# A change to a kernel

A Trainium2 kernel in raw Bass. Each change is traced through the code before it is run; then its result is given, and at the end why.

## The inputs

From the reference program:

~~~python
kernel_name = 'mk_perceiver_d1_seqx_r8_8704a6'
~~~

The reference program's inputs, by name, type and shape:

~~~text
x: float32 [1, 64, 256]
ctx_2048: float32 [1, 6272, 256]
L0_xattn_Wq: float32 [256, 256]
L0_xattn_Wk: float32 [256, 256]
L0_xattn_Wv: float32 [256, 256]
L0_attn_wq_codes: float32 [256, 2048]
L0_attn_wq_scales: float32 [8, 2048]
L0_attn_bq: float32 [2048]
L0_attn_wk_codes: float32 [256, 2048]
L0_attn_wk_scales: float32 [8, 2048]
L0_attn_bk: float32 [2048]
L0_attn_wv_codes: float32 [256, 2048]
L0_attn_wv_scales: float32 [8, 2048]
L0_attn_bv: float32 [2048]
L0_attn_wo_codes: float32 [2048, 256]
L0_attn_wo_scales: float32 [64, 256]
L0_attn_bo: float32 [256]
L0_ffn_gate_w: float32 [8, 256]
L0_ffn_gate_bias: float32 [8]
L0_ffn_shared_gw: float32 [704, 256]
L0_ffn_shared_dw: float32 [256, 352]
L0_ffn_up_w: float32 [8, 352, 256]
L0_ffn_down_w: float32 [8, 256, 176]
~~~

## The kernel

This version passes the check below. Parts that the changes do not touch are left out, as marked.

~~~python
from contextlib import ExitStack
import concourse.bass as bass
from concourse import mybir
F32 = mybir.dt.float32
F32R = mybir.dt.float32r
F16 = mybir.dt.float16
U32 = mybir.dt.uint32
ACT = mybir.ActivationFunctionType
ALU = mybir.AluOpType
AX_X = mybir.AxisListType.X
P = 128
N = 64
D = 256
DC = D // P
M = 6272
T = M // P
XH, XD = 32, 8
PAIRS = XH // 2
TERMS = 3
ROWS = TERMS * XD
RT = P // 2
PR = 2 * ROWS
KC = PAIRS * RT // P
VW = 2 * XD + 1
CT = 32
# ... lines 26 to 33 stand in the diff
RING = 2
NSL = DC * FEAT // WS
NB = D // QB
NQKV = 3 * NSL
# ... lines 38 to 43 stand in the diff
LOOP0 = 1 - PV
ITERS = (T - PROJ - 1 - LOOP0) // U
# ... lines 46 to 49 left out
class Tile:
# ... lines 51 to 58 left out
    def count(self, per=1, plus=0):
        at = per * self.c + plus
# ... lines 61 to 75 left out
        body(Tile(None, c))
def wait(engine, semaphore, count):
# ... lines 78 to 84 stand in the diff
        def sem(name):
            return stack.enter_context(nc.semaphore(name))
        once = {}
        def ready(name):
            if name not in once:
                once[name] = sem(name)
# ... lines 91 to 97 stand in the diff
        wq_sb = sb("wq_sb", [P, DC, D])
        wkv_f = sb("wkv_f", [P, DC, 2 * D])
        wkv_hi = sb("wkv_hi", [P, DC, 2 * D], F32R)
        wkv_lo = sb("wkv_lo", [P, DC, 2 * D], F32R)
        w_all = sb("w_all", [P, 4 * NSL, WS])
        s_ring = sb("s_ring", [P, RING, WS])
# ... lines 104 to 114 stand in the diff
        k_sq = sb("k_sq", [P, 2, D])
        k_ss = sb("k_ss", [P, 2, XH])
# ... lines 117 to 119 left out
        k12 = sb("k12", [P, 4, PAIRS, RT], F16)
        v_flat = sb("v_flat", [P, 8 * PAIRS * VW])
        v_sb = v_flat[:].rearrange("p (s r v) -> p s r v", s=8, r=PAIRS)
        kT = sb("kT", [P, 4, KC, P], F16)
# ... lines 124 to 135 stand in the diff
        mv = sb("mv", [N, 2])
        rs = sb("rs", [N, 4])
        q_f = sb("q_f", [N, D])
        q_sq = sb("q_sq", [N, D])
        q_ss = sb("q_ss", [N, 3, XH])
        q_n = sb("q_n", [N, D])
        q_room = sb("q_room", [N, PAIRS, RT], F16)
        o_sb = sb("o_sb", [P, CG * P])
        o_den = sb("o_den", [N, 2, PAIRS])
# ... lines 145 to 180 stand in the diff
        ln_done, r_done, kn_done = sem("ln_done"), sem("r_done"), sem("kn_done")
        k1_done, k2_done, v_done = sem("k1_done"), sem("k2_done"), sem("v_done")
        keys_in = [sem(f"keys_in{k}") for k in range(4)]
        scores_mm, exp_done, pv_done = sem("scores_mm"), sem("exp_done"), sem("pv_done")
# ... lines 185 to 198 stand in the diff
        def key_part(tile, a):
            return key_parts(tile)[:, :, :, a, :]
        block = stack.enter_context(nc.Block())
        @block.sync
        def _(sp):
            sp.dma_start(x_sb[:], x).then_inc(ready("x_in"), 16)
            sp.dma_start(wkv_f[:], xwkv).then_inc(ready("wkv_in"), 16)
            def load(t):
                if t >= 4:
                    sp.wait_ge(ctx_hi_done, t - 3)
                    sp.wait_ge(ctx_lo_done, t - 3)
                sp.dma_start(ctx_f[:, t % 4], ctx_t[t]).then_inc(ctx_in[t % 4], 16)
            def turn(t):
                sp.wait_ge(k2_done, t + 1)
                if t >= 4:
                    sp.wait_ge(scores_mm, 2 * t - 6)
                rows = k12[:, t % 4].rearrange("p r w -> p (r w)")
                sp.dma_start_transpose(kT[:, t % 4], rows).then_inc(keys_in[t % 4], 16)
            def load_codes(u):
                sp.dma_start(w_all[:, u], codes[:, u]).then_inc(codes_in[u % RING], 16)
            def load_scales(u):
                sp.wait_ge(ring_free[u % RING], u // RING + 1)
                if u < NQKV:
                    sp.dma_start(s_ring[:, u % RING, 0:512], scales[u].unsqueeze(0).to_broadcast(
                        [P // NB, NB, 512])).then_inc(scales_in[u % RING], 16)
# ... lines 224 to 237 stand in the diff
            for t in range(2, T + LAG):
                if t >= LAG:
                    turn(t - LAG)
                if t < T:
# ... lines 242 to 245 left out
                if 0 <= u < UNITS and piece == 1:
                    load_scales(u)
# ... lines 248 to 259 stand in the diff
            pool.memset(q_room[:, :, PR:RT], 0.0).then_inc(ready("pads"), 1)
            pool.memset(k12[:, :, :, PR:RT], 0.0).then_inc(ready("pads"), 1)
            pool.memset(zeros[:], 0.0).then_inc(ready("zeros"), 1)
# ... lines 263 to 265 left out
            def dequantise(u):
# ... lines 267 to 273 left out
                nc.gpsimd.tensor_tensor(w, w, s, ALU.mult).then_inc(ring_free[u % RING], 1)
            for c in range(FIRST, LAST + 1):
                t = Tile(None, c)
                split, keys = t.ahead(PROJ + 1), t.ahead(TR)
                if split.exists():
                    wait(pool, ctx_hi_done, split.count(plus=1))
                    nc.gpsimd.tensor_tensor(ctx_lo[:, split.slot(2)], ctx_f[:, split.slot(4)],
                                            ctx_hi[:, split.slot(2)].bitcast(F32),
                                            ALU.subtract).then_inc(ctx_lo_done, 1)
                if keys.exists():
                    wait(pool, k1_done, keys.count(plus=1))
                    nc.gpsimd.tensor_tensor(
                        key_part(keys, 2),
                        k_n[:, keys.slot(2)].rearrange("p (r h d) -> p r h d", h=2, d=XD),
                        key_part(keys, 0), ALU.subtract).then_inc(k2_done, 1)
# ... lines 289 to 297 left out
        def _(act):
# ... lines 299 to 304 left out
            def queries_copied():
                act.wait_ge(ready("q_mm"), 1)
                nc.scalar.activation(q_f[:], ps[0:N, 0, 0:D], ACT.Copy).then_inc(ready("q_copied"), 1)
            def queries_rms():
                act.wait_ge(ready("q_ss"), 1)
                nc.scalar.activation(q_ss[:, 1], q_ss[:, 0], ACT.Ln, bias=eps_rms[0:N],
                                     scale=1.0 / XD).then_inc(ready("q_ln"), 1)
                act.wait_ge(ready("q_ln"), 1)
                nc.scalar.activation(q_ss[:, 2], q_ss[:, 1], ACT.Exp, scale=-0.5).then_inc(ready("q_r"), 1)
            def exps(t, half):
                wait(act, scores_mm, t.count(2, half + 1))
                wait(act, pv_done, t.count(2, half - 3))
                nc.scalar.activation(probs[:, t.slot(2), half], ps_scores[half].rearrange("p b n -> p (b n)"),
                                     ACT.Exp).then_inc(exp_done, 1)
            def step(t):
# ... lines 320 to 322 left out
                if r.exists():
# ... lines 324 to 326 left out
                    nc.scalar.activation(k_sq[:, a], ps_kv[a][:, 0:D], ACT.Square).then_inc(sq_done, 1)
                if t.exists():
                    exps(t, 1)
                if r.exists():
                    wait(act, ss_done, r.count(plus=1))
                    nc.scalar.activation(k_ln[:, a], k_ss[:, a], ACT.Ln, bias=eps_rms[:],
                                         scale=1.0 / XD).then_inc(ln_done, 1)
                    wait(act, ln_done, r.count(plus=1))
                    wait(act, kn_done, r.count(plus=-1))
# ... lines 336 to 363 stand in the diff
            dve.wait_ge(st, 1)
            nc.vector.bn_aggr(mv[:], bn[:]).then_inc(st, 1)
            dve.wait_ge(st, 2)
            newton = ready(name + "_newton")
            nc.vector.tensor_scalar(rs[:, 2:3], mv[:, 1:2], LN_EPS, None, ALU.add).then_inc(newton, 1)
            dve.wait_ge(newton, 1)
            dve.wait_ge(ready(name + "_r"), 1)
            nc.vector.tensor_scalar(rs[:, 3:4], rs[:, 2:3], rs[:, 1:2], rs[:, 1:2], ALU.mult,
                                    ALU.mult).then_inc(newton, 1)
            dve.wait_ge(newton, 2)
            nc.vector.tensor_scalar(rs[:, 2:3], rs[:, 3:4], -0.5, 1.5, ALU.mult, ALU.add).then_inc(newton, 1)
            dve.wait_ge(newton, 3)
            nc.vector.tensor_scalar(rs[:, 3:4], rs[:, 2:3], rs[:, 1:2], None, ALU.mult).then_inc(newton, 1)
            dve.wait_ge(newton, 4)
            nc.vector.tensor_scalar(h_sb[:].rearrange("p (c r b) -> p b c r", c=DC, b=NB),
                                    src.rearrange("p (b c r) -> p b c r", b=NB, c=DC), mv[:, 0:1], rs[:, 3:4],
                                    ALU.subtract, ALU.mult).then_inc(ready(name + "_h"), 1)
        @block.vector
        def _(dve):
# ... lines 383 to 387 left out
            nc.vector.tensor_copy(ident16[:], ident[:]).then_inc(ready("ident16"), 1)
            dve.wait_ge(ready("wkv_in"), 16)
            nc.vector.tensor_copy(wkv_hi[:], wkv_f[:]).then_inc(ready("wkv_hi"), 1)
# ... lines 391 to 423 left out
            def step(t):
# ... lines 425 to 442 left out
                if r.exists():
# ... lines 444 to 446 left out
                    nc.vector.tensor_tensor(
                        kn, ps_kv[r.slot(2)][:, 0:D].rearrange("p (h d) -> p h d", d=XD),
                        k_r[:, r.slot(2)].unsqueeze(2).to_broadcast([P, XH, XD]), ALU.mult).then_inc(kn_done, 1)
# ... lines 450 to 453 left out
                    pairs = k_n[:, r.slot(2)].rearrange("p (r h d) -> p r h d", h=2, d=XD)
# ... lines 455 to 457 left out
            dve.wait_ge(pv_done, 2 * T)
            nc.vector.tensor_copy(o_sb[:], ps_o).then_inc(ready("o_sb"), 1)
            dve.wait_ge(ready("oT_cross"), 1)
            nc.vector.reciprocal(o_den[:], ps_oT[:, :, :, VW - 1]).then_inc(ready("o_den"), 1)
            dve.wait_ge(ready("o_den"), 1)
            for h in range(2):
                nc.vector.tensor_tensor(
                    o_cat[:, :, h, :], ps_oT[:, h, :, h * XD:(h + 1) * XD],
                    o_den[:, h].unsqueeze(2).to_broadcast([N, PAIRS, XD]), ALU.mult).then_inc(ready("o_cat"), 1)
            dve.wait_ge(ready("o_cat"), 2)
            nc.vector.tensor_tensor(x1[:], x_sb[:], o_cat[:].rearrange("p r h d -> p (r h d)"), ALU.add).then_inc(
                ready("x1"), 1)
            dve.wait_ge(ready("x1"), 1)
            layernorm_dve(dve, "ln2", x1[:])
            dve.wait_ge(ready("small_in"), 4 * 16)
            nc.vector.tensor_tensor(x1b[:], x1[:], bo_sb[:], ALU.add).then_inc(ready("x1b"), 1)
# ... lines 474 to 514 stand in the diff
            nc.vector.tensor_copy(hT[:], ps[:, 5, 0:DC * N].rearrange("p (c n) -> p c n", c=DC)).then_inc(
# ... lines 516 to 518 left out
            def link(i):
                route[0] += 1
                i.then_inc(r, 1)
                dve.wait_ge(r, route[0])
            dve.wait_ge(ready("gate_scores"), 1)
# ... lines 524 to 526 left out
            link(nc.vector.max_index(g_idx[:], g_top[:], g_sel[:]))
            link(nc.vector.tensor_copy(g_idf[:], g_idx[:]))
            link(nc.vector.tensor_scalar(g_m1[:], iota[:], g_idf[:, 0:1], None, ALU.is_equal))
            link(nc.vector.scalar_tensor_tensor(g_m[:], iota[:], g_idf[:, 1:2], g_m1[:], ALU.is_equal, ALU.add))
# ... lines 531 to 559 stand in the diff
                pe.wait_ge(ready(name + "_h"), 1)
                for c in range(DC):
                    last = nc.tensor.transpose(ps[:, 5, c * N:(c + 1) * N], h_sb[:, c * P:(c + 1) * P],
# ... lines 563 to 568 stand in the diff
                return last
            pe.wait_ge(ready("eye_in"), 16)
            transpose_h("ln1")
            pe.wait_ge(ready("zeros"), 1)
# ... lines 573 to 575 left out
            def queries_mm():
                pe.wait_ge(ready("wq_in"), 16)
                contract(ps[0:N, 0, 0:D], lambda c: wq_sb[:, c, :]).then_inc(ready("q_mm"), 1)
            def queries_turned():
# ... lines 580 to 582 left out
                for c in range(KC):
                    last = nc.tensor.transpose(ps[:, 1, :].bitcast(F16)[:, c * N:(c + 1) * N],
                                               flat[:, c * P:(c + 1) * P], ident16[0:N, 0:N])
                last.then_inc(ready("qT_mm"), 1)
                pe.wait_ge(ready("q_blk"), 2)
                pe.wait_ge(ready("v_ones"), 1)
            def scores(t, half):
# ... lines 590 to 592 left out
                for k in range(PAIRS // 2):
                    r = half * PAIRS // 2 + k
                    e, at = k % 2, k // 2 * P
                    rows = slice(e * RT, e * RT + PR)
                    last = nc.tensor.matmul(ps_scores[half][:, e, at:at + P], kT[rows, t.slot(4), r // 2],
# ... lines 598 to 600 left out
            def values(t, half):
# ... lines 602 to 604 left out
                for k in range(PAIRS // 2):
                    r = half * PAIRS // 2 + k
                    j, g = r % CG, r // CG
                    at = k % 2 * 512 + k // 2 * P
                    last = nc.tensor.matmul(ps_o[CT * j:CT * j + VW, g * P:(g + 1) * P], v_sb[:, t.slot(8), r],
                                            probs[:, t.slot(2), half, at:at + P], start=False,
                                            stop=False, skip_group_check=True)
                last.then_inc(pv_done, 1)
            def step(t):
# ... lines 614 to 620 left out
                if kv.exists():
# ... lines 622 to 627 left out
                    for n, (lhs, rhs) in enumerate(terms):
                        last = nc.tensor.matmul(ps_kv[a], lhs, rhs, start=(n == 0), stop=(n == len(terms) - 1))
                    last.then_inc(kv_mm, 1)
            steps(pe, step, {-4: queries_mm, -2: queries_turned})
            pe.wait_ge(ready("o_sb"), 1)
            for h in range(2):
                for g in range(CG):
# ... lines 635 to 729 stand in the diff
           L0_ffn_gate_w, L0_ffn_gate_bias, L0_ffn_shared_gw, L0_ffn_shared_dw, L0_ffn_up_w,
           L0_ffn_down_w):
    import numpy as np
    import concourse.bacc as bacc
    from concourse.bass_utils import run_bass_kernel_spmd
    def rows(w):
        w = np.asarray(w)
        return w.reshape(NB, DC, P // NB, w.shape[1]).transpose(2, 0, 1, 3).reshape(P, DC, w.shape[1])
# ... lines 738 to 745 left out
    codes = [np.stack(codes, axis=2).reshape(P, NQKV, WS)]
    codes.append(np.asarray(L0_attn_wo_codes).reshape(SH, P // QB, QB, D).transpose(2, 1, 0, 3).reshape(P, NSL, WS))
    scales = [np.asarray(c).reshape(NB, NSL, 512).transpose(1, 0, 2)
# ... lines 749 to 755 stand in the diff
        "xwq": rows(np.asarray(L0_xattn_Wq).T),
        "xwkv": wkv.T.reshape(DC, P, 2 * D).transpose(1, 0, 2),
        "codes": np.concatenate(codes, axis=1),
        "scales": np.stack(scales, axis=1).reshape(NQKV, NB, 512),
        "wo_scales": wo_scales.reshape(NSL, P // QB, WS),
        "qkv_bias": np.stack([np.asarray(b).reshape(SH, SD)
                              for b in (L0_attn_bq, L0_attn_bk, v_cols(np.asarray(L0_attn_bv).reshape(1, FEAT)))])
        .transpose(2, 0, 1),
# ... lines 764 to 775 stand in the diff
    nc = bacc.Bacc("TRN2", target_bir_lowering=False, num_devices=1)
    args = [nc.dram_tensor(n, a.shape, mybir.dt.from_np(a.dtype), kind="ExternalInput").ap()
            for n, a in arrays.items()]
    out = nc.dram_tensor("out", (N, D), F32, kind="ExternalOutput").ap()
# ... lines 780 to 782 left out
~~~

## The check

Each version is built for the chip and then run in the instruction-level simulator with its race detector on. The run must end, and the outputs must be finite and agree with the reference within bounds. A version can fail by a data race, a semaphore race, a deadlock, NaN or inf, wrong values, a read of memory that it has not written, or a refusal by the build. The simulator fills memory that was never written with NaN and refuses most reads of bytes that still belong to an earlier tile.

## Change 1, to the kernel above

~~~diff
--- before.py
+++ after.py
@@ -26,8 +26,8 @@
 CG = P // CT
 HALF = N * XH // 2
 SH, SD = 16, 128
-GH = 4
-G = SH // GH
+HJ = SH // 2
+HB = HJ // 2
 FEAT = SH * SD
 QB = 32
 WS = 1024
@@ -38,6 +38,7 @@
 UNITS = 4 * NSL
 E, TOPK, H, HS = 8, 2, 176, 352
 HC = H // 2
+NR = E // 2 + 1
 U = 8
 PROJ, KV, TR, PV = 5, 4, 3, -1
 FIRST, LAST = -(PROJ + 1), T - PV
@@ -78,7 +79,7 @@
     if count is not None:
         engine.wait_ge(semaphore, count)
 def perceiver(nc, x, ctx_t, xwq, xwkv, codes, scales, wo_scales, qkv_bias, bo, gate_w, gate_bias,
-              shared_gw, shared_dw, up_w, down_w, eye, expert_ids, pair_heads, out):
+              up_w, down_w, eye, expert_ids, pair_heads, out):
     with ExitStack() as stack:
         def sb(name, shape, dt=F32):
             return stack.enter_context(nc.sbuf_tensor(name, shape, dt))
@@ -91,7 +92,7 @@
             return once[name]
         ident = sb("ident", [P, P])
         ident16 = sb("ident16", [P, P], F16)
-        iota = sb("iota", [N, E])
+        iota = sb("iota", [P, E])
         eps_ln = sb("eps_ln", [P, 1])
         eps_rms = sb("eps_rms", [P, 1])
         x_sb = sb("x_sb", [N, D])
@@ -104,11 +105,9 @@
         bias_t = sb("bias_t", [SD, 3, SH])
         bo_sb = sb("bo_sb", [N, D])
         gate_sb = sb("gate_sb", [P, DC, E])
-        gb_sb = sb("gb_sb", [N, E])
-        sgw_sb = sb("sgw_sb", [P, DC, 2 * HS])
-        sdw_sb = sb("sdw_sb", [P, 3, D])
-        up_sb = sb("up_sb", [P, DC, E, 2 * H])
-        dn_sb = sb("dn_sb", [HC, E, 2, D])
+        gb_sb = sb("gb_sb", [P, E])
+        up_sb = sb("up_sb", [P, DC, NR, 2, 2 * H])
+        dn_sb = sb("dn_sb", [HC, NR, 2, 2, D])
         ctx_f = sb("ctx_f", [P, 4, DC, P])
         ctx_hi = sb("ctx_hi", [P, 2, DC, P], F32R)
         ctx_lo = sb("ctx_lo", [P, 2, DC, P], F32R)
@@ -124,12 +123,8 @@
         q_blk = sb("q_blk", [P, KC, 2, N], F16)
         blk_mask = sb("blk_mask", [P, 2])
         zeros = sb("zeros", [P, 512], F16)
-        cuts = [0]
-        for size in (2 * HS, 2 * HS, HS, E * H, 2 * E * N, 3 * N):
-            cuts.append(cuts[-1] + size)
-        room = sb("room", [P, cuts[-1]])
+        room = sb("room", [P, 4 * HALF])
         probs = room[:, 0:4 * HALF].rearrange("p (s h n) -> p s h n", s=2, h=2)
-        tok_v = room[0:N, 0:FEAT]
         h_sb = sb("h_sb", [N, D])
         hT = sb("hT", [P, DC, N])
         bn = sb("bn", [N, 6])
@@ -145,36 +140,41 @@
         o_cat = sb("o_cat", [N, PAIRS, 2, XD])
         x1 = sb("x1", [N, D])
         x1b, x2 = q_f, q_sq
-        qT = wkv_f[:].rearrange("p c (h n) -> p (c h) n", n=N)
-        oT = wq_sb[:].rearrange("p c (h n) -> p (c h) n", n=N)
-        kTs = ctx_f[:].rearrange("p s c (h n) -> p (s c h) n", n=N)
-        s_p = k12[0:N].rearrange("p s r w -> p (s r w)").bitcast(F32).rearrange("p (h n) -> p h n", n=N)[:, 0:SH]
-        pT = kT[0:N].rearrange("p s c m -> p (s c m)").bitcast(F32).rearrange("p (h n) -> p h n", n=N)[:, 0:SH]
-        s_max = sb("s_max", [N, SH])
-        s_sum = sb("s_sum", [N, SH])
-        s_inv = sb("s_inv", [N, SH])
-        g_sc = sb("g_sc", [N, E])
-        g_sel = sb("g_sel", [N, E])
-        g_top = sb("g_top", [N, E])
-        g_idx = sb("g_idx", [N, E], U32)
-        g_idf = sb("g_idf", [N, E])
-        g_m1 = sb("g_m1", [N, E])
-        g_m = sb("g_m", [N, E])
-        g_w = sb("g_w", [N, E])
-        g_sum = sb("g_sum", [N, 2])
-        g_we = sb("g_we", [N, E])
-        sig, act_g, h_sh, h_ex, heT, hsT = (room[:, a:b] for a, b in zip(cuts, cuts[1:]))
-        sig = sig[0:N].rearrange("p (s n) -> p s n", s=2)
-        act_g = act_g[0:N].rearrange("p (s n) -> p s n", s=2)
-        h_sh = h_sh[0:N]
-        h_ex = h_ex[0:N].rearrange("p (e n) -> p e n", e=E)
-        heT = heT[0:HC].rearrange("p (k n) -> p k n", n=N)
-        hsT = hsT.rearrange("p (c n) -> p c n", n=N)
+        qk_sb = room[:, 0:FEAT].rearrange("p (w s n) -> p w s n", w=2, s=2)
+        v_tok = room[:, FEAT:FEAT + 1024]
+        pT = room[:, 3072:3584].rearrange("p (i m) -> p i m", m=P)
+        s_p = room[:, 3584:4096].rearrange("p (i b k) -> p i b k", b=2, k=N)
+        qkT = kT[:].rearrange("p s c m -> p (s c m)").bitcast(F32).rearrange(
+            "p (w j b n) -> p w j b n", w=2, j=HJ, b=2)
+        oT = k12[:].rearrange("p s r w -> p (s r w)").bitcast(F32)[:, 0:1024].rearrange(
+            "p (b j n) -> p b j n", b=2, j=HJ)
+        s_max = sb("s_max", [P, 4, 2])
+        s_sum = sb("s_sum", [P, 4, 2])
+        s_inv = sb("s_inv", [P, 4, 2])
+        g_sc = sb("g_sc", [P, E])
+        g_sel = sb("g_sel", [P, E])
+        g_top = sb("g_top", [P, E])
+        g_idx = sb("g_idx", [P, E], U32)
+        g_idf = sb("g_idf", [P, E])
+        g_m1 = sb("g_m1", [P, E])
+        g_m = sb("g_m", [P, E])
+        g_w = sb("g_w", [P, E])
+        g_sum = sb("g_sum", [P, 2])
+        g_we = sb("g_we", [P, E // 2])
+        sig, act_g, hid = (room[:, k * NR * H:(k + 1) * NR * H].rearrange("p (r n) -> p r n", n=H) for k in range(3))
+        heT = room[0:HC, 3 * NR * H:3 * NR * H + 2 * NR * P].rearrange("p (r s m) -> p r s m", r=NR, s=2)
         ps = stack.enter_context(nc.psum_tensor("ps", [P, 8, 512], F32))
         ps_scores = [ps[:, 0:2, :], ps[:, 2:4, :]]
         ps_kv = [ps[:, 4, :], ps[:, 5, :]]
         ps_o = ps[:, 6, :]
         ps_oT = ps[0:N, 0:2, :].rearrange("p s (r v) -> p s r v", v=CT)
+        ps_qk = [[ps[:, 0, :], ps[:, 2, :]], [ps[:, 1, :], ps[:, 3, :]]]
+        ps_qkT = [[ps[:, 6, :], ps[:, 0, :]], [ps[:, 7, :], ps[:, 1, :]]]
+        ps_v = [ps[:, 4, :], ps[:, 5, :]]
+        ps_s = [ps[:, 2 + s, 0:2 * P] for s in range(2)]
+        ps_pT = [ps[:, 6 + s, 0:2 * P] for s in range(2)]
+        ps_oTh = [ps[:, b, :].rearrange("p (j n) -> p j n", n=N) for b in range(2)]
+        ps_wo, ps_down = ps[:, 7, 0:D], ps[:, 6, 0:D]
         ctx_in = [sem(f"ctx_in{k}") for k in range(4)]
         ctx_hi_done, ctx_lo_done = sem("ctx_hi_done"), sem("ctx_lo_done")
         kv_mm, sq_done, ss_done = sem("kv_mm"), sem("sq_done"), sem("ss_done")
@@ -185,14 +185,13 @@
         codes_in = [sem(f"codes_in{k}") for k in range(RING)]
         scales_in = [sem(f"scales_in{k}") for k in range(RING)]
         ring_free = [sem(f"ring_free{k}") for k in range(RING)]
-        qk_mm, v_mm, v_out = sem("qk_mm"), sem("v_mm"), sem("v_out")
-        biased, att_mm, att_max, att_shifted = (
-            sem("biased"), sem("att_mm"), sem("att_max"), sem("att_shifted"))
-        att_exp, att_sum, att_inv, att_p, pT_mm, pT_out = (
-            sem("att_exp"), sem("att_sum"), sem("att_inv"), sem("att_p"), sem("pT_mm"), sem("pT_out"))
-        oT_mm, oT_out = sem("oT_mm"), sem("oT_out")
-        up_mm, sig_done, gs_done, hid_done, hT_mm = (
-            sem("up_mm"), sem("sig_done"), sem("gs_done"), sem("hid_done"), sem("hT_mm"))
+        qk_mm, v_mm, q_out, k_out, v_out = sem("qk_mm"), sem("v_mm"), sem("q_out"), sem("k_out"), sem("v_out")
+        att_qT, att_kT, biased = sem("att_qT"), sem("att_kT"), sem("biased")
+        att_mm, att_max, att_shifted = sem("att_mm"), sem("att_max"), sem("att_shifted")
+        att_exp, att_sum, att_inv, att_p = sem("att_exp"), sem("att_sum"), sem("att_inv"), sem("att_p")
+        pT_mm, pT_out, oT_mm, oT_out = sem("pT_mm"), sem("pT_out"), sem("oT_mm"), sem("oT_out")
+        up_mm, sig_done, gs_done, hid_done, hT_mm, hT_out = (
+            sem("up_mm"), sem("sig_done"), sem("gs_done"), sem("hid_done"), sem("hT_mm"), sem("hT_out"))
         q_parts = q_room[:, :, 0:PR].rearrange("p r (h a d) -> p r h a d", h=2, a=TERMS)
         def key_parts(tile):
             return k12[:, tile.slot(4), :, 0:PR].rearrange("p r (h a d) -> p r h a d", h=2, a=TERMS)
@@ -224,14 +223,11 @@
                 else:
                     sp.dma_start(s_ring[:, u % RING], wo_scales[u - NQKV].unsqueeze(0).to_broadcast(
                         [QB, P // QB, WS])).then_inc(scales_in[u % RING], 16)
-            def load_expert(e):
-                sp.dma_start(up_sb[:, :, e], up_w[:, :, e]).then_inc(ready("experts_in"), 16)
-                sp.dma_start(dn_sb[:, e], down_w[:, e]).then_inc(ready("experts_in"), 16)
+            def load_round(r):
+                sp.dma_start(up_sb[:, :, r], up_w[:, :, r]).then_inc(ready("up_in"), 16)
+                sp.dma_start(dn_sb[:, r], down_w[:, r]).then_inc(ready("down_in"), 16)
             small = ((bias_t[:], qkv_bias), (bo_sb[:], bo.to_broadcast([N, D])), (gate_sb[:], gate_w),
-                     (gb_sb[:], gate_bias.to_broadcast([N, E])))
-            large = ((sgw_sb[:], shared_gw),
-                     (sdw_sb[:, 0:2], shared_dw[0:2 * P].rearrange("(c p) n -> p c n", p=P)),
-                     (sdw_sb[0:HS - 2 * P, 2], shared_dw[2 * P:HS]))
+                     (gb_sb[:], gate_bias.to_broadcast([P, E])))
             for t in range(2):
                 load(t)
             sp.dma_start(wq_sb[:], xwq).then_inc(ready("wq_in"), 16)
@@ -248,12 +244,10 @@
                 if 2 <= t < 2 + len(small):
                     dst, src = small[t - 2]
                     sp.dma_start(dst, src).then_inc(ready("small_in"), 16)
-            for dst, src in large:
-                sp.dma_start(dst, src).then_inc(ready("tail_in"), 16)
-            for e in range(E):
-                load_expert(e)
+            for r in range(NR):
+                load_round(r)
             sp.wait_ge(ready("y"), 1)
-            sp.dma_start(out, x1[:]).then_inc(ready("out_written"), 16)
+            sp.dma_start(out, x_sb[:]).then_inc(ready("out_written"), 16)
             sp.wait_ge(ready("out_written"), 16)
         @block.gpsimd
         def _(pool):
@@ -336,28 +330,34 @@
                     nc.scalar.activation(k_r[:, a], k_ln[:, a], ACT.Exp, scale=-0.5).then_inc(r_done, 1)
             steps(act, step, {-4: queries_copied, -3: queries_rms})
             layernorm_act(act, "ln2")
-            for g in range(G + 1):
-                if g >= 1:
-                    act.wait_ge(pT_mm, g)
-                    nc.scalar.activation(pT[:, (g - 1) * GH:g * GH], ps[0:N, 5, 0:GH * N].rearrange(
-                        "p (h n) -> p h n", n=N), ACT.Copy).then_inc(pT_out, 1)
-                if g < G:
-                    act.wait_ge(v_mm, g + 1)
-                    nc.scalar.activation(tok_v[:, g * 512:(g + 1) * 512], ps[0:N, 2], ACT.Copy).then_inc(v_out, 1)
-                    heads = slice(g * GH, (g + 1) * GH)
-                    act.wait_ge(att_shifted, g + 1)
-                    nc.scalar.activation(s_p[:, heads], s_p[:, heads], ACT.Exp,
-                                         scale=float(SD) ** -0.5).then_inc(att_exp, 1)
+            for s in range(2):
+                act.wait_ge(qk_mm, 2 * s + 1)
+                nc.scalar.activation(qk_sb[:, 0, s], ps_qk[0][s], ACT.Copy).then_inc(q_out, 1)
+                act.wait_ge(qk_mm, 2 * s + 2)
+                nc.scalar.activation(qk_sb[:, 1, s], ps_qk[1][s], ACT.Copy).then_inc(k_out, 1)
+            for s in range(2):
+                pairs = slice(2 * s, 2 * s + 2)
+                act.wait_ge(att_shifted, s + 1)
+                nc.scalar.activation(s_p[:, pairs], s_p[:, pairs], ACT.Exp, scale=float(SD) ** -0.5).then_inc(att_exp, 1)
+                act.wait_ge(v_mm, s + 1)
+                nc.scalar.activation(v_tok[:, s * 512:(s + 1) * 512], ps_v[s], ACT.Copy).then_inc(v_out, 1)
+                act.wait_ge(pT_mm, s + 1)
+                nc.scalar.activation(pT[:, pairs], ps_pT[s].rearrange("p (i m) -> p i m", m=P),
+                                     ACT.Copy).then_inc(pT_out, 1)
             layernorm_act(act, "ln3")
             act.wait_ge(ready("gate_mm"), 1)
-            nc.scalar.activation(g_sc[:], ps[0:N, 6, 0:E], ACT.Sigmoid).then_inc(ready("gate_scores"), 1)
-            for g in range(E + 1):
-                act.wait_ge(up_mm, g + 1)
-                if g >= 2:
-                    act.wait_ge(gs_done, g - 1)
-                w = HS if g == 0 else H
-                nc.scalar.activation(sig[:, g % 2, 0:w], ps[0:N, 1 if g == 0 else 2 + (g - 1) % 4, 0:w],
-                                     ACT.Sigmoid).then_inc(sig_done, 1)
+            nc.scalar.activation(g_sc[:], ps[:, 6, 0:E], ACT.Sigmoid).then_inc(ready("gate_scores"), 1)
+            def hidden_out(r):
+                act.wait_ge(hT_mm, r + 1)
+                nc.scalar.activation(heT[:, r], ps[0:HC, r, 0:2 * P].rearrange("p (s m) -> p s m", s=2),
+                                     ACT.Copy).then_inc(hT_out, 1)
+            for r in range(NR):
+                act.wait_ge(up_mm, r + 1)
+                nc.scalar.activation(sig[:, r], ps[:, r, 0:H], ACT.Sigmoid).then_inc(sig_done, 1)
+                if r >= 2:
+                    hidden_out(r - 2)
+            for r in range(NR - 2, NR):
+                hidden_out(r)
         def layernorm_dve(dve, name, src):
             st = ready(name + "_stats")
             nc.vector.bn_stats(bn[:], src).then_inc(st, 1)
@@ -474,41 +474,53 @@
             dve.wait_ge(ready("ln2_hT_mm"), 1)
             nc.vector.tensor_copy(hT[:], ps[:, 5, 0:DC * N].rearrange("p (c n) -> p c n", c=DC)).then_inc(
                 ready("ln2_hT"), 1)
-            for g in range(G + 1):
-                heads = slice(g * GH, (g + 1) * GH)
-                if g < G:
-                    dve.wait_ge(qk_mm, g + 1)
-                    for w, dst in enumerate((qT, kTs)):
-                        nc.vector.tensor_tensor(
-                            dst[:, heads], ps[:, g % 2, w * GH * N:(w + 1) * GH * N].rearrange(
-                                "p (h n) -> p h n", n=N),
-                            bias_t[:, w, heads].unsqueeze(2).to_broadcast([SD, GH, N]), ALU.add).then_inc(
-                            biased, 1)
-                if g >= 1:
-                    dve.wait_ge(oT_mm, g)
+            def turned(w, s, turned_mm):
+                dve.wait_ge(turned_mm, s + 1)
+                heads = slice(s * HB, (s + 1) * HB)
+                nc.vector.tensor_tensor(
+                    qkT[:, w, heads], ps_qkT[w][s].rearrange("p (j b n) -> p j b n", j=HB, b=2),
+                    bias_t[:, w].rearrange("p (b j) -> p j b", b=2)[:, heads].unsqueeze(3).to_broadcast([SD, HB, 2, N]),
+                    ALU.add).then_inc(biased, 1)
+            def shifted(s):
+                sc = ps_s[s].rearrange("p (i b k) -> p i b k", i=2, b=2)
+                pairs = slice(2 * s, 2 * s + 2)
+                dve.wait_ge(att_mm, s + 1)
+                nc.vector.tensor_reduce(s_max[:, pairs], sc, AX_X, ALU.max).then_inc(att_max, 1)
+                dve.wait_ge(att_max, s + 1)
+                nc.vector.tensor_tensor(s_p[:, pairs], sc, s_max[:, pairs].unsqueeze(3).to_broadcast([P, 2, 2, N]),
+                                        ALU.subtract).then_inc(att_shifted, 1)
+            def normalised(s):
+                pairs = slice(2 * s, 2 * s + 2)
+                dve.wait_ge(att_exp, s + 1)
+                nc.vector.tensor_reduce(s_sum[:, pairs], s_p[:, pairs], AX_X, ALU.add).then_inc(att_sum, 1)
+                dve.wait_ge(att_sum, s + 1)
+                nc.vector.reciprocal(s_inv[:, pairs], s_sum[:, pairs]).then_inc(att_inv, 1)
+                dve.wait_ge(att_inv, s + 1)
+                nc.vector.tensor_tensor(s_p[:, pairs], s_p[:, pairs], s_inv[:, pairs].unsqueeze(3).to_broadcast(
+                    [P, 2, 2, N]), ALU.mult).then_inc(att_p, 1)
+            def values_out(s):
+                heads = slice(s * HB, (s + 1) * HB)
+                dve.wait_ge(oT_mm, s + 1)
+                for b in range(2):
                     nc.vector.tensor_tensor(
-                        oT[:, (g - 1) % 2 * GH:(g - 1) % 2 * GH + GH],
-                        ps[:, 6, 0:GH * N].rearrange("p (h n) -> p h n", n=N),
-                        bias_t[:, 2, (g - 1) * GH:g * GH].unsqueeze(2).to_broadcast([SD, GH, N]),
+                        oT[:, b, heads], ps_oTh[b][:, heads],
+                        bias_t[:, 2, b * HJ + s * HB:b * HJ + (s + 1) * HB].unsqueeze(2).to_broadcast([SD, HB, N]),
                         ALU.add).then_inc(oT_out, 1)
-                if g < G:
-                    sc = ps[0:N, 4, 0:GH * N].rearrange("p (h n) -> p h n", n=N)
-                    dve.wait_ge(att_mm, g + 1)
-                    nc.vector.tensor_reduce(s_max[:, heads], sc, AX_X, ALU.max).then_inc(att_max, 1)
-                    dve.wait_ge(att_max, g + 1)
-                    nc.vector.tensor_tensor(s_p[:, heads], sc, s_max[:, heads].unsqueeze(2).to_broadcast(
-                        [N, GH, N]), ALU.subtract).then_inc(att_shifted, 1)
-                if g < G:
-                    dve.wait_ge(att_exp, g + 1)
-                    nc.vector.tensor_reduce(s_sum[:, heads], s_p[:, heads], AX_X, ALU.add).then_inc(att_sum, 1)
-                    dve.wait_ge(att_sum, g + 1)
-                    nc.vector.reciprocal(s_inv[:, heads], s_sum[:, heads]).then_inc(att_inv, 1)
-                    dve.wait_ge(att_inv, g + 1)
-                    nc.vector.tensor_tensor(s_p[:, heads], s_p[:, heads], s_inv[:, heads].unsqueeze(2)
-                                            .to_broadcast([N, GH, N]), ALU.mult).then_inc(att_p, 1)
+            turned(0, 0, att_qT)
+            turned(1, 0, att_kT)
+            shifted(0)
+            turned(0, 1, att_qT)
+            turned(1, 1, att_kT)
+            normalised(0)
+            shifted(1)
+            normalised(1)
+            values_out(0)
+            values_out(1)
             dve.wait_ge(ready("wo_mm"), 1)
             dve.wait_ge(ready("x1b"), 1)
-            nc.vector.tensor_tensor(x2[:], ps[0:N, 7, 0:D], x1b[:], ALU.add).then_inc(ready("x2"), 1)
+            nc.vector.tensor_tensor(x1[:], ps_wo[0:N], x1b[:], ALU.add).then_inc(ready("x2_half"), 1)
+            dve.wait_ge(ready("x2_half"), 1)
+            nc.vector.tensor_tensor(x2[:], ps_wo[N:P], x1[:], ALU.add).then_inc(ready("x2"), 1)
             dve.wait_ge(ready("x2"), 1)
             layernorm_dve(dve, "ln3", x2[:])
             dve.wait_ge(ready("ln3_hT_mm"), 1)
@@ -531,29 +543,24 @@
             link(nc.vector.tensor_tensor(g_w[:], g_m[:], g_sc[:], ALU.mult))
             link(nc.vector.tensor_reduce(g_sum[:, 0:1], g_w[:], AX_X, ALU.add))
             link(nc.vector.reciprocal(g_sum[:, 1:2], g_sum[:, 0:1]))
-            link(nc.vector.tensor_scalar(g_we[:], g_w[:], g_sum[:, 1:2], None, ALU.mult))
-            for g in range(E + 1):
-                w = HS if g == 0 else H
-                gate = ps[0:N, 1 if g == 0 else 2 + (g - 1) % 4, 0:w]
-                up = ps[0:N, 0, 0:HS] if g == 0 else ps[0:N, 2 + (g - 1) % 4, H:2 * H]
-                dve.wait_ge(sig_done, g + 1)
-                nc.vector.tensor_tensor(act_g[:, g % 2, 0:w], gate, sig[:, g % 2, 0:w], ALU.mult).then_inc(gs_done, 1)
-                dve.wait_ge(gs_done, g + 1)
-                if g == 0:
-                    nc.vector.tensor_tensor(h_sh, up, act_g[:, 0], ALU.mult).then_inc(hid_done, 1)
+            for a in range(2):
+                nc.vector.tensor_scalar(g_we[a * N:(a + 1) * N], g_w[a * N:(a + 1) * N, a * E // 2:(a + 1) * E // 2],
+                                        g_sum[a * N:(a + 1) * N, 1:2], None, ALU.mult).then_inc(ready("weights"), 1)
+            for r in range(NR):
+                gate, up = ps[:, r, 0:H], ps[:, r, H:2 * H]
+                dve.wait_ge(sig_done, r + 1)
+                nc.vector.tensor_tensor(act_g[:, r], gate, sig[:, r], ALU.mult).then_inc(gs_done, 1)
+                dve.wait_ge(gs_done, r + 1)
+                if r == 0:
+                    nc.vector.tensor_tensor(hid[:, r], up, act_g[:, r], ALU.mult).then_inc(hid_done, 1)
+                    dve.wait_ge(ready("weights"), 2)
                 else:
-                    nc.vector.scalar_tensor_tensor(h_ex[:, g - 1], up, g_we[:, g - 1:g], act_g[:, g % 2, 0:w],
+                    nc.vector.scalar_tensor_tensor(hid[:, r], up, g_we[:, r - 1:r], act_g[:, r],
                                                    ALU.mult, ALU.mult).then_inc(hid_done, 1)
-            dve.wait_ge(hT_mm, 1)
-            nc.vector.tensor_copy(hsT[:, 0:2], ps[:, 0, 0:2 * N].rearrange("p (c n) -> p c n", n=N)).then_inc(
-                ready("hsT"), 1)
-            nc.vector.tensor_copy(hsT[0:HS - 2 * P, 2], ps[0:HS - 2 * P, 0, 2 * N:3 * N]).then_inc(ready("hsT"), 1)
-            for b in range(2):
-                dve.wait_ge(hT_mm, b + 2)
-                nc.vector.tensor_copy(heT[:, b * E:(b + 1) * E], ps[0:HC, 6 + b].rearrange(
-                    "p (c n) -> p c n", n=N)).then_inc(ready("heT"), 1)
             dve.wait_ge(ready("down_mm"), 1)
-            nc.vector.tensor_tensor(x1[:], ps[0:N, 1, 0:D], x2[:], ALU.add).then_inc(ready("y"), 1)
+            nc.vector.tensor_tensor(x1[:], ps_down[0:N], x2[:], ALU.add).then_inc(ready("y_half"), 1)
+            dve.wait_ge(ready("y_half"), 1)
+            nc.vector.tensor_tensor(x_sb[:], ps_down[N:P], x1[:], ALU.add).then_inc(ready("y"), 1)
         @block.tensor
         def _(pe):
             def transpose_h(name):
@@ -563,6 +570,9 @@
                                                ident[0:N, 0:N])
                 last.then_inc(ready(name + "_hT_mm"), 1)
                 pe.wait_ge(ready(name + "_hT"), 1)
+            def keep_busy(n):
+                for _ in range(n):
+                    nc.tensor.matmul(ps[:, 3, :], zeros[:, 0:P], zeros[:], start=True, stop=True, skip_group_check=True)
             def contract(dst, rhs, **flags):
                 for c in range(DC):
                     last = nc.tensor.matmul(dst, hT[:, c, :], rhs(c), start=(c == 0), stop=(c == DC - 1))
@@ -635,95 +645,116 @@
                     at = g * P + h * N
                     last = nc.tensor.transpose(ps[0:N, h, g * P:(g + 1) * P], o_sb[:, at:at + N], ident[:])
             last.then_inc(ready("oT_cross"), 1)
+            keep_busy(16)
             transpose_h("ln2")
             for k in range(RING):
                 pe.wait_ge(ring_free[k], UNITS // RING + 1)
+            def project(dst, w, s):
+                for c in range(DC):
+                    for b in range(2):
+                        last = nc.tensor.matmul(dst[b * N:(b + 1) * N], hT[:, c, :],
+                                                w_all[:, 3 * (2 * b + s) + w, c * 512:(c + 1) * 512],
+                                                start=(c == 0), stop=(c == DC - 1), skip_group_check=True)
+                return last
+            def turn_heads(w, s, copied, done):
+                pe.wait_ge(copied, s + 1)
+                for j in range(HB):
+                    last = nc.tensor.transpose(ps_qkT[w][s][:, j * P:(j + 1) * P],
+                                               qk_sb[:, w, s, j * SD:(j + 1) * SD], ident[:])
+                last.then_inc(done, 1)
+            def attend(s):
+                pe.wait_ge(biased, 2 * s + 2)
+                for j in range(s * HB, (s + 1) * HB):
+                    a, i = j % 2, j // 2 % 2
+                    for b in range(2):
+                        at = (2 * i + b) * N
+                        last = nc.tensor.matmul(ps_s[s][a * N:(a + 1) * N, at:at + N], qkT[:, 0, j, b],
+                                                qkT[:, 1, j, b], start=True, stop=True, skip_group_check=True)
+                last.then_inc(att_mm, 1)
+            def turn_probs(s):
+                pe.wait_ge(att_p, s + 1)
+                for i in range(2):
+                    last = nc.tensor.transpose(ps_pT[s][:, i * P:(i + 1) * P],
+                                               s_p[:, 2 * s + i].rearrange("p b k -> p (b k)"), ident[:])
+                last.then_inc(pT_mm, 1)
+            def weigh(s):
+                pe.wait_ge(v_out, s + 1)
+                pe.wait_ge(pT_out, s + 1)
+                for j in range(s * HB, (s + 1) * HB):
+                    a, i = j % 2, j // 2
+                    for b in range(2):
+                        last = nc.tensor.matmul(ps_oTh[b][:, j], v_tok[b * N:(b + 1) * N, j * SD:(j + 1) * SD],
+                                                pT[b * N:(b + 1) * N, i, a * N:(a + 1) * N], start=True, stop=True,
+                                                skip_group_check=True)
+                last.then_inc(oT_mm, 1)
             wo = w_all[:, NQKV:].rearrange("p s (h n) -> p (s h) n", n=D)
-            for g in range(G + 1):
-                if g < G:
-                    if g >= 2:
-                        pe.wait_ge(biased, 2 * (g - 1))
-                    for w in range(2):
-                        for h in range(GH):
-                            for c in range(DC):
-                                at = c * 512 + h * SD
-                                last = nc.tensor.matmul(
-                                    ps[:, g % 2, (w * GH + h) * N:(w * GH + h + 1) * N],
-                                    w_all[:, 3 * g + w, at:at + SD], hT[:, c, :],
-                                    start=(c == 0), stop=(c == DC - 1))
-                    last.then_inc(qk_mm, 1)
-                if g >= 1:
-                    pe.wait_ge(att_p, g)
-                    if g >= 2:
-                        pe.wait_ge(pT_out, g - 1)
-                    for h in range(GH):
-                        last = nc.tensor.transpose(ps[0:N, 5, h * N:(h + 1) * N], s_p[:, (g - 1) * GH + h],
-                                                   ident[0:N, 0:N])
-                    last.then_inc(pT_mm, 1)
-                if g < G:
-                    if g >= 1:
-                        pe.wait_ge(v_out, g)
-                    contract(ps[0:N, 2], lambda c: w_all[:, 3 * g + 2, c * 512:(c + 1) * 512]).then_inc(v_mm, 1)
-                if g >= 1:
-                    pe.wait_ge(v_out, g)
-                    pe.wait_ge(pT_out, g)
-                    if g >= 2:
-                        pe.wait_ge(oT_out, g - 1)
-                    for h in range(GH):
-                        k = (g - 1) * GH + h
-                        last = nc.tensor.matmul(ps[:, 6, h * N:(h + 1) * N], tok_v[:, k * SD:(k + 1) * SD],
-                                                pT[:, k], start=True, stop=True)
-                    last.then_inc(oT_mm, 1)
-                if g < G:
-                    pe.wait_ge(biased, 2 * (g + 1))
-                    if g >= 1:
-                        pe.wait_ge(att_shifted, g)
-                    for h in range(GH):
-                        last = nc.tensor.matmul(ps[0:N, 4, h * N:(h + 1) * N], qT[:, g * GH + h],
-                                                kTs[:, g * GH + h], start=True, stop=True)
-                    last.then_inc(att_mm, 1)
-                if g >= 1:
-                    pe.wait_ge(oT_out, g)
-                    for h in range(GH):
-                        k = (g - 1) * GH + h
-                        last = nc.tensor.matmul(ps[0:N, 7, 0:D], oT[:, (g - 1) % 2 * GH + h], wo[:, k],
-                                                start=(k == 0), stop=(k == SH - 1))
-            last.then_inc(ready("wo_mm"), 1)
-            pe.wait_ge(ready("tail_in"), 3 * 16)
-            pe.wait_ge(ready("experts_in"), 2 * E * 16)
+            def join_heads(s):
+                pe.wait_ge(oT_out, 2 * s + 2)
+                for j in range(s * HB, (s + 1) * HB):
+                    for b in range(2):
+                        last = nc.tensor.matmul(ps_wo[b * N:(b + 1) * N], oT[:, b, j], wo[:, b * HJ + j],
+                                                start=(j == 0), stop=(j == HJ - 1), skip_group_check=True)
+                return last
+            project(ps_qk[0][0], 0, 0).then_inc(qk_mm, 1)
+            project(ps_qk[1][0], 1, 0).then_inc(qk_mm, 1)
+            turn_heads(0, 0, q_out, att_qT)
+            project(ps_qk[0][1], 0, 1).then_inc(qk_mm, 1)
+            turn_heads(1, 0, k_out, att_kT)
+            project(ps_qk[1][1], 1, 1).then_inc(qk_mm, 1)
+            pe.wait_ge(q_out, 2)
+            attend(0)
+            turn_heads(0, 1, q_out, att_qT)
+            turn_heads(1, 1, k_out, att_kT)
+            project(ps_v[0], 2, 0).then_inc(v_mm, 1)
+            attend(1)
+            turn_probs(0)
+            project(ps_v[1], 2, 1).then_inc(v_mm, 1)
+            weigh(0)
+            turn_probs(1)
+            weigh(1)
+            pe.wait_ge(pT_out, 2)
+            join_heads(0)
+            join_heads(1).then_inc(ready("wo_mm"), 1)
+            keep_busy(13)
             transpose_h("ln3")
-            contract(ps[0:N, 6, 0:E], lambda c: gate_sb[:, c, :]).then_inc(ready("gate_mm"), 1)
-            contract(ps[0:N, 0, 0:HS], lambda c: sgw_sb[:, c, 0:HS])
-            contract(ps[0:N, 1, 0:HS], lambda c: sgw_sb[:, c, HS:2 * HS]).then_inc(up_mm, 1)
-            for e in range(E):
-                if e >= 4:
-                    pe.wait_ge(hid_done, e - 2)
-                contract(ps[0:N, 2 + e % 4, 0:2 * H], lambda c: up_sb[:, c, e, :]).then_inc(up_mm, 1)
-            pe.wait_ge(hid_done, 1)
-            for c in range(3):
-                w = min(P, HS - c * P)
-                last = nc.tensor.transpose(ps[0:w, 0, c * N:(c + 1) * N], h_sh[:, c * P:c * P + w],
-                                           ident[0:N, 0:N])
-            last.then_inc(hT_mm, 1)
+            for a in range(2):
+                for c in range(DC):
+                    last = nc.tensor.matmul(ps[a * N:(a + 1) * N, 6, 0:E], hT[:, c, :], gate_sb[:, c, :],
+                                            start=(c == 0), stop=(c == DC - 1), skip_group_check=True)
+            last.then_inc(ready("gate_mm"), 1)
+            pe.wait_ge(ready("up_in"), NR * 16)
+            def go_up(r):
+                for c in range(DC):
+                    for a in range(2):
+                        last = nc.tensor.matmul(ps[a * N:(a + 1) * N, r, 0:2 * H], hT[:, c, :], up_sb[:, c, r, a],
+                                                start=(c == 0), stop=(c == DC - 1), skip_group_check=True)
+                last.then_inc(up_mm, 1)
+            def turn_hidden(r):
+                pe.wait_ge(hid_done, r + 1)
+                for s in range(2):
+                    last = nc.tensor.transpose(ps[0:HC, r, s * P:(s + 1) * P], hid[:, r, s * HC:(s + 1) * HC], ident[:])
+                last.then_inc(hT_mm, 1)
+            def go_down(r):
+                pe.wait_ge(hT_out, r + 1)
+                for s in range(2):
+                    for a in range(2):
+                        last = nc.tensor.matmul(ps_down[a * N:(a + 1) * N], heT[:, r, s, a * N:(a + 1) * N],
+                                                dn_sb[:, r, a, s], start=(r == 0 and s == 0),
+                                                stop=(r == NR - 1 and s == 1), skip_group_check=True)
+                return last
+            for r in range(3):
+                go_up(r)
+            turn_hidden(0)
+            go_up(3)
+            turn_hidden(1)
+            pe.wait_ge(ready("down_in"), NR * 16)
             pe.wait_ge(ready("gate_scores"), 1)
-            for e in range(E):
-                pe.wait_ge(hid_done, e + 2)
-                for c in range(2):
-                    k = 2 * e + c
-                    last = nc.tensor.transpose(ps[0:HC, 6 + k // 8, k % 8 * N:(k % 8 + 1) * N],
-                                               h_ex[:, e, c * HC:(c + 1) * HC], ident[0:N, 0:N])
-                if e % 4 == 3:
-                    last.then_inc(hT_mm, 1)
-            pe.wait_ge(ready("hsT"), 2)
-            for c in range(3):
-                w = min(P, HS - c * P)
-                nc.tensor.matmul(ps[0:N, 1, 0:D], hsT[0:w, c], sdw_sb[0:w, c], start=(c == 0), stop=False)
-            for k in range(2 * E):
-                if k % 8 == 0:
-                    pe.wait_ge(ready("heT"), k // 8 + 1)
-                last = nc.tensor.matmul(ps[0:N, 1, 0:D], heT[:, k], dn_sb[:, k // 2, k % 2], start=False,
-                                        stop=(k == 2 * E - 1))
-            last.then_inc(ready("down_mm"), 1)
+            go_down(0)
+            go_up(4)
+            for r in range(2, NR):
+                turn_hidden(r)
+                go_down(r - 1)
+            go_down(NR - 1).then_inc(ready("down_mm"), 1)
 def kernel(x, ctx_2048, L0_xattn_Wq, L0_xattn_Wk, L0_xattn_Wv, L0_attn_wq_codes, L0_attn_wq_scales,
            L0_attn_bq, L0_attn_wk_codes, L0_attn_wk_scales, L0_attn_bk, L0_attn_wv_codes,
            L0_attn_wv_scales, L0_attn_bv, L0_attn_wo_codes, L0_attn_wo_scales, L0_attn_bo,
@@ -749,7 +780,12 @@
               for c in (L0_attn_wq_scales, L0_attn_wk_scales, wv_scales)]
     wo_scales = np.asarray(L0_attn_wo_scales).reshape(NSL, WS // D, P // QB, D).transpose(0, 2, 1, 3)
     mask = (np.arange(P) % RT // ROWS)[:, None] == np.arange(2)
-    up = np.asarray(L0_ffn_up_w).reshape(E * 2 * H, D).T
+    shared_up = np.asarray(L0_ffn_shared_gw).reshape(2, 2, H, D)[::-1].transpose(1, 0, 2, 3).reshape(1, 2, 2 * H, D)
+    up = np.asarray(L0_ffn_up_w).reshape(2, E // 2, 2 * H, D).transpose(1, 0, 2, 3)
+    up = np.concatenate([shared_up, up]).reshape(NR * 2 * 2 * H, D).T
+    shared_down = np.asarray(L0_ffn_shared_dw).T.reshape(1, 2, 2, HC, D)
+    down = np.asarray(L0_ffn_down_w).transpose(0, 2, 1).reshape(2, E // 2, 2, HC, D).transpose(1, 0, 2, 3, 4)
+    down = np.concatenate([shared_down, down])
     arrays = {
         "x": np.asarray(x).reshape(N, D),
         "ctx_t": np.asarray(ctx_2048).reshape(T, P, DC, P).transpose(0, 3, 2, 1),
@@ -764,12 +800,10 @@
         "bo": np.asarray(L0_attn_bo).reshape(1, D),
         "gate_w": rows(np.asarray(L0_ffn_gate_w).T),
         "gate_bias": np.asarray(L0_ffn_gate_bias).reshape(1, E),
-        "shared_gw": rows(np.asarray(L0_ffn_shared_gw).T),
-        "shared_dw": np.asarray(L0_ffn_shared_dw).T,
-        "up_w": rows(up).reshape(P, DC, E, 2 * H),
-        "down_w": np.asarray(L0_ffn_down_w).transpose(2, 0, 1).reshape(2, HC, E, D).transpose(1, 2, 0, 3),
+        "up_w": rows(up).reshape(P, DC, NR, 2, 2 * H),
+        "down_w": down.transpose(3, 0, 1, 2, 4),
         "eye": np.eye(P, dtype=np.float32),
-        "expert_ids": np.tile(np.arange(E, dtype=np.float32), (N, 1)),
+        "expert_ids": np.tile(np.arange(E, dtype=np.float32), (P, 1)),
         "pair_heads": mask.astype(np.float32),
     }
     arrays = {n: np.ascontiguousarray(a) for n, a in arrays.items()}
~~~

### Trace

1. Hunks in order.
 - Constants: HJ=8, HB=4, NR=5.
 - Signature: shared_gw and shared_dw go.
 - Tiles: iota, gb_sb and g_* widen to 128 partitions. up_sb is [P,2,5,2,352], dn_sb is [88,5,2,2,256], and `room` is 4*HALF = 4096 floats.
 - Views: qk_sb, v_tok, pT and s_p in `room`; qkT over kT; oT over k12; ps_qk, ps_qkT, ps_v, ps_s, ps_pT, ps_oTh, ps_wo and ps_down over eight banks.
 - Semaphores: q_out, k_out, att_qT, att_kT and hT_out are new.
 - SP: load_round with up_in and down_in; output comes from x_sb.
 - ACT: q/k/v/pT copies, five sigmoids, hidden_out.
 - DVE: turned, shifted, normalised, values_out, halves added in two steps.
 - PE: keep_busy, project, attend, weigh, join_heads, go_up, turn_hidden, go_down.
 - Host: up and down weights are packed in rounds.

2. Space. up, sgw, sdw and dn together were 5632+1408+768+4096 = 11904 floats; now 7040+5120 = 12160, so +256. `room` was 704+704+352+1408+1024+192 = 4384 and is now 4096, so -288. The small tiles shrink too. The total does not grow.

3. Overlays. qk_sb takes 0:2048, v_tok 2048:3072, pT 3072:3584, s_p 3584:4096. For the FFN, three views of 880 floats end at 2640, and heT adds 1280, ending at 3920. kT holds 4*8*128 = 4096 halves, which is 2048 floats, equal to 2*8*2*64. k12 holds 2048 floats and oT uses 1024. All bounds hold. The old readers are PE or transposing DMAs that PE had waited for, and each new writer waits for a later PE increment.

4. Is keep_busy harmless? It writes bank 3. The first call follows `pe.wait_ge(ready("o_sb"), 1)`, itself behind all exps. The second follows turn_probs(1), which waited att_p 2, after DVE's last read of ps_s[1]. `zeros` was waited for before the loop. Both calls are ordered.

5. Projection counts. qk_mm goes 1 (q0, bank 0), 2 (k0, bank 1), 3 (q1, bank 2), 4 (k1, bank 3). ACT waits 2s+1 and 2s+2 in that order. The b halves sit on partitions 0:64 and 64:128, hence different quadrants, so each start flag clears only its own bits. Head 8b+4s+j comes from slice 3*(2b+s)+w, matching the old 3*g+w.

6. Turns and scores. turn_heads writes bank 6 after q_out 1, bank 7 after k_out 1, bank 0 after q_out 2, bank 1 after k_out 2. attend(0) writes bank 2 behind `pe.wait_ge(q_out, 2)`. attend(1) writes bank 3 after k_out 2 and biased 4. The bias view is [128,4,2,64] on both sides. Scores land at a = j%2, column (2i+b)*64, as shifted reads them.

7. Is there a cycle of waits? DVE runs turned(0,0), turned(1,0), shifted(0), turned(0,1), turned(1,1), normalised(0), shifted(1), normalised(1), values_out. PE issues attend(1) before turn_probs(0), so shifted(1) can be met. ACT does exp, v and pT for s=0 and then s=1, and PE issues each producer in that order. No cycle appears.

8. weigh(0). For b=0 it reads rows 0:64 and writes bank 0; for b=1 it reads rows 64:128 and writes bank 1. The row tiles therefore use different banks. Columns j=0..3 are written, after biased 4 freed both banks. oT_mm becomes 1.

9. weigh(1). It waits `pe.wait_ge(v_out, s + 1)` and `pe.wait_ge(pT_out, s + 1)`, both 2, then writes columns j=4..7 (floats 256:512) of the same banks 0 and 1. Has DVE finished with those banks? values_out(0) reads `ps_oTh[b][:, heads]`, floats 0:256 of banks 0 and 1, once oT_mm is 1. It stands behind normalised(1) on DVE. Its increments are oT_out 1 and 2, and PE first waits oT_out in join_heads(0), after weigh(1). The removed code had `pe.wait_ge(oT_out, g - 1)` before its second write to bank 6.

10. Can another chain order them? att_p 2 comes from normalised(1), before values_out(0). From it PE turns two blocks, ACT copies them, pT_out becomes 2, and weigh(1) starts. From the same point DVE starts values_out(0). The two chains share only their beginning, so nothing orders the bank reads against the PE writes. The bytes are disjoint, but the Trainium skill's PSUM page makes same bank and quadrant at the same time a PSUM_COLLISION between TensorE and VectorE, even at disjoint columns. Both accesses cover all four quadrants. The overlap is reachable: two 256-element PSUM reads take roughly as long as the transposes plus one ACT copy.

11. The output projection. ps_wo is bank 7; ps_pT[1] was read before pT_out 2, which is waited for. join_heads waits oT_out 2 and 4, and two increments per s meet those. `ps_wo[N:P]` is one PSUM input and x1 one SBUF input, so the rule on two SBUF inputs in different quadrants is not touched. x1 is waited for by x2_half.

12. FFN. go_up(r) uses bank r; bank 4 was freed by v_out 1. turn_hidden(r) waits hid_done r+1, after ACT's and DVE's reads of that bank. go_down uses bank 6 after gate_scores. ACT's hidden_out(0) follows sigmoid 2 (up_mm 3), and go_up(4) needs only hT_out 1. These waits are met.

13. Host data. shared_gw is reversed so that gate comes first, as old bank 1 held its second half. Expert 4a+r-1 is weighted by g_we[a, r-1], cut from g_w columns 4a:4a+4. down ends as [88,5,2,2,256]. Values agree.

14. Ranking. The arithmetic, counts and overlays trace clean. The one fault found is weigh(1) writing banks 0 and 1 with no order against values_out(0)'s reads. Its bytes do not overlap, so the result hinges on the detector judging PSUM by bank, which the listed check suggests. The forecast is a PSUM bank conflict; the alternative is a pass.

Verdict before the run: it fails with a data race (chance of passing: 42 in 100).

### Result

The version failed with a data race.

~~~text
PsumBankConflict: PSUM bank conflict (core 0): PE WRITE(ps) and the earlier DVE READ(ps) both use PSUM bank 0, partitions 0-31, and nothing orders them: the earlier instruction is DVE instruction #295 and engine PE is only synchronized with DVE instructions through #294.
Prior Instruction I-1417 : DVE TensorTensor wait:S[oT_mm]>=1 out=[dt.float32@k12_set:[[2048, 128], [1, 256]]] in=[dt.float32@ps_set:[[4096, 128], [1, 256]], dt.float32@bias_t_set+32:[[48, 128], [1, 4], [0, 64]]] op=AluOpType.add  update:S[oT_out]++1
Current Instruction I-2501 :  PE Matmult wait:S[pT_out]>=2 out=[dt.float32@ps_set+256:[[4096, 128], [1, 64]]] in=[dt.float32@room_set+3328:[[4096, 64], [1, 64]], dt.float32@room_set+2560:[[4096, 64], [1, 128]]] start_tensor_calc=True stop_tensor_calc=True tile_size=(64, 128) tile_position=(0, 0) 
~~~

## Trying a fix

Steps 9 and 10 found it: DVE #295 (I-1417) is the first add of values_out(0), reading bank 0 after oT_mm 1; PE's I-2501 is weigh(1), which knows DVE only through #294. weigh(1) must wait for oT_out 2, covering banks 0 and 1.

~~~diff
--- before.py
+++ after.py
@@ -681,4 +681,6 @@
                 pe.wait_ge(v_out, s + 1)
                 pe.wait_ge(pT_out, s + 1)
+                if s >= 1:
+                    pe.wait_ge(oT_out, 2 * s)
                 for j in range(s * HB, (s + 1) * HB):
                     a, i = j % 2, j // 2
~~~

Both adds of values_out(0) then precede any matmul of weigh(1), so neither bank is shared. No cycle arises: those adds need oT_mm 1 from weigh(0) and DVE's earlier work, all fed by PE instructions before weigh(1). oT_out 3 and 4 follow oT_mm 2, hence the new wait, so the count is exact. No space is added. The remaining risk is a second fault in the FFN or the packed host data, which the stop hid. Chance of passing: 86 in 100.

The patched version passed the check.

The run confirms that the wait for `oT_out` 2 ends the conflict and that no second fault showed; the patched version was not run on a chip. The patch cures the fault and gives up the overlap of `values_out(0)` with `weigh(1)`. "so neither bank is shared" holds only of any one moment: both still use banks 0 and 1, now in turn. Calling `join_heads(0)`, behind its `pT_out` wait, ahead of `weigh(1)` should supply the same order.

## Why change 1 failed

The deciding rule goes by bank and quadrant, from the message and the Trainium skill's PSUM page, so disjoint columns do not help. Before the change, the reuse of bank 6 was ordered by `pe.wait_ge(oT_out, g - 1)`, and already by the `pe.wait_ge(oT_out, g)` of the previous pass, which stood before that pass's output projection. A chip would be harmed when the accesses overlap: the page reports `PSUM_COLLISION`, status 1004, and mostly wrong read data. Not run there.

The trace in hindsight. The forecast of the trace was right. Steps 9 and 10 decided it, and the message names that very pair.
Step 3 is false in "The old readers are PE or transposing DMAs": Pool also reads k12 through `key_part(keys, 0)`, ordered by `k2_done`.
Step 12 is false in "go_up(4) needs only hT_out 1": it is also queued behind `hid_done` 2 in `turn_hidden(1)`, `down_in` 80 and `gate_scores`; still no cycle.
Step 7 is false in "PE issues each producer in that order": ACT takes `turn_probs(0)`'s result before it needs `attend(1)`'s, but PE issues `attend(1)` first, as the same step says; still no cycle, since neither `biased` 4 nor any wait that PE meets before `attend(1)` needs anything from `turn_probs(0)`.
The claim in step 10 that the reads take "roughly as long" as the PE and ACT chain is an estimate, not run.
Step 14 is unsupported in "which the listed check suggests": the printed check says nothing of PSUM banks. The failing run settles that doubt: between two engines the detector judges PSUM by bank and partition group, not by bytes.

To carry over. When the use of PSUM banks or the order of the stages changes, list for each access to a bank the wait, direct or through a chain, that orders it after every other engine's earlier access to the same bank and quadrant, reads included, even when the columns are disjoint.
